# A change to a kernel

A Trainium2 kernel in raw Bass. Each change is traced through the code before it is run; then its result is given, and at the end why.

## The inputs

From the reference program:

~~~python
kernel_name = 'mk_decoder_preln_d2_seqx_r8_99a5a8'
~~~

The reference program's inputs, by name, type and shape:

~~~text
x: float32 [4, 256, 256]
ctx_2048: float32 [4, 256, 256]
itok_BxS_13_99985: int32 [4, 256]
L0_attn_Wqkv: float32 [256, 768]
L0_attn_Wo: float32 [256, 256]
L0_ffn_Wg: float32 [16, 256]
L0_ffn_W1: float32 [16, 176, 256]
L0_ffn_W3: float32 [16, 176, 256]
L0_ffn_W2: float32 [16, 256, 176]
L0_ffn_Ws1: float32 [352, 256]
L0_ffn_Ws3: float32 [352, 256]
L0_ffn_Ws2: float32 [256, 352]
L1_attn_w_qkv: float32 [768, 256]
L1_attn_w_proj: float32 [256, 256]
L1_ffn_w_gate: float32 [1024, 256]
L1_ffn_w_up: float32 [1024, 256]
L1_ffn_w_down: float32 [256, 1024]
L1_ffn_ln_weight: float32 [1024]
~~~

## The kernel

This version passes the check below. Parts that the changes do not touch are left out, as marked.

~~~python
from contextlib import ExitStack
import numpy as np
import concourse.bass as bass
from concourse import mybir
ALU = mybir.AluOpType
ACT = mybir.ActivationFunctionType
AX = mybir.AxisListType
F32 = mybir.dt.float32
F16 = mybir.dt.float16
BF16 = mybir.dt.bfloat16
I32 = mybir.dt.int32
U32 = mybir.dt.uint32
RADD = bass.bass_isa.ReduceOp.add
RMAX = bass.bass_isa.ReduceOp.max
P = 128
B, S, D = 4, 256, 256
T = B * S
KT = D // P
JT = S // P
# ... lines 20 to 59 left out
def is_mixed(it):
    return 2 <= it < ITS
W_COLS = KT * MOE_PAD
W_SLICE = W_COLS // B
HASH_ROW = 64
TERN = 2048
def max_bank(it, n):
    return 2 if is_mixed(it - 1) else MAX_BANKS[n % 3]
def exp_bank(it, n):
    return 2 if is_mixed(it) else 2 + 2 * (n % 2)
def back_bank(it):
    return 0 if is_mixed(it) else 1
# ... lines 72 to 79 left out
def constants():
# ... lines 81 to 86 left out
    th = np.outer(np.arange(S, dtype=np.float32), inv).astype(np.float32)
    cos, sin = np.cos(th).astype(np.float32), np.sin(th).astype(np.float32)
    c[:, C_COS:C_COS + 32] = np.repeat(cos, 2, axis=1).reshape(JT, P, HD).transpose(1, 0, 2).reshape(P, 32)
    s2 = np.stack([-sin, sin], axis=-1).reshape(S, HD)
# ... lines 91 to 107 left out
        self.sem, self.per = sem, per
    def at(self, turn, k):
        return turn * self.per + k
def decoder(nc, x, tok, w0, wg, ctxT, w1, w3, w2, tern, lnw, const, ident16, sel0, sel1, out):
    ctx = ExitStack()
    with ctx:
        cursor = [-(-nc.sbuf_base // 32) * 32]
        def sb(name, shape, dt, at=None):
# ... lines 116 to 126 left out
        id16 = sb("id16", [P, P], F16)
# ... lines 128 to 153 left out
        yah = sb("yah", [P, 3, KT, S], F16)
        yal = sb("yal", [P, 3, KT, S], F16)
        qTs, kTs = zip(*[(sb(f"qT{n}", [P, H // 2, S], F16), sb(f"kT{n}", [P, H // 2, S], F16)) for n in range(2)])
# ... lines 157 to 167 left out
        yTh = sb("yTh", [P, KT, S], F16)
        yTl = sb("yTl", [P, KT, S], F16)
# ... lines 170 to 178 left out
        mT = sb("mT", [P, S], BF16)
        oTs = sb("oTs", [P, 2, S], F32)
# ... lines 181 to 207 left out
        ctk = sb("ctk", [P, JT, P], F16)
        cT = sb("cT", [HASH_ROW + E1, T], F16)
# ... lines 210 to 244 left out
        fyT = sb("fyT", [P, 2, KT, S], F16, at=w_at + 45376)
        ps = ctx.enter_context(nc.psum_tensor("ps", [P, 8, 512], F32))
        def bank16(n, dt=F16):
            return ps[:, n, :].bitcast(dt)
# ... lines 249 to 289 left out
        st_a = sig("st_a", 2)
        st_d = sig("st_d", 2)
        s_max = sig("s_max", 6)
        mx_ok = sig("mx_ok", 12)
# ... lines 294 to 312 left out
        ctk_ok = sig("ctk_ok")
        lg_ex = sig("lg_ex")
        cw_T = sig("cw_T")
        cw_ok = sig("cw_ok")
# ... lines 317 to 347 left out
        for it in range(ITS):
# ... lines 349 to 353 left out
        for it in range(ITS):
# ... lines 355 to 358 left out
        for it in range(ITS):
# ... lines 360 to 363 left out
        def _(sp):
# ... lines 365 to 367 left out
            sp.dma_start(id16[:, :], ident16).then_inc(d_c.sem, 16)
# ... lines 369 to 393 left out
        def _(g):
# ... lines 395 to 441 left out
            g.memset(ctk[:, :, :], 1.0).then_inc(k_pool.sem, 1)
# ... lines 443 to 501 left out
        def _(pe):
            def turn32(src, ready, value, bank=7):
                pe.wait_ge(ready, value)
                for kt in range(KT):
                    for j in range(JT):
                        mm = pe.transpose(ps[:, bank, kt * S + j * P:kt * S + (j + 1) * P],
                                          src[:, j, kt * P:(kt + 1) * P], ident)
                mm.then_inc(fT.sem, 1)
            def turn16(src, ready, value):
                pe.wait_ge(ready.sem, value)
                for kt in range(KT):
                    for j in range(JT):
                        mm = pe.transpose(bank16(7)[:, kt * S + j * P:kt * S + (j + 1) * P],
                                          src[:, j, kt * P:(kt + 1) * P], id16[:, :])
# ... lines 516 to 522 left out
            def unit(n):
                first = 8 * (n // 3)
                return ([first + 2 * i for i in range(4)], P) if n % 3 == 0 else \
                       ([first + 4 * (n % 3 - 1) + 2 * i for i in range(2)], S)
            def stack(it, u):
                if u == 0:
                    pe.wait_ge(qk_st.sem, qk_st.at(it, 2))
                    pe.wait_ge(v_ok.sem, v_ok.at(it, 2))
                if u == 2:
                    pe.wait_ge(st_a.sem, st_a.at(it, 1))
                if u == 3:
                    pe.wait_ge(st_d.sem, st_d.at(it, 1))
                src = (qst, kst)[u % 2]
                for pair in range(4):
                    for j in range(JT):
                        h = 8 * (u // 2) + 2 * pair
                        mm = pe.transpose(bank16(6 + u % 2)[:, pair * S + j * P:pair * S + (j + 1) * P],
                                          src[:, j, h:h + 2, :].rearrange("p h c -> p (h c)"), id16[:, :])
                mm.then_inc(st_T.sem, 1)
            def scores_max(it, n):
                if it == ITS:
                    return
                qT, kT = qTs[it % 2], kTs[it % 2]
                if n % 3 == 0:
                    pe.wait_ge(st_a.sem, st_a.at(it, n // 3 + 1))
                    pe.wait_ge(st_d.sem, st_d.at(it, n // 3 + 1))
                if is_mixed(it - 1):
                    if n == 0:
                        pe.wait_ge(p_ok.sem, p_ok.at(it - 1, 12))
                    else:
                        pe.wait_ge(mx_ok.sem, mx_ok.at(it, 2 * n))
                elif n >= 3:
                    pe.wait_ge(mx_ok.sem, mx_ok.at(it, 2 * (n - 3) + 2))
                elif n < 2 and it:
                    pe.wait_ge(p_ok.sem, p_ok.at(it - 1, 10 + 2 * n))
                elif n == 2 and it:
                    pe.wait_ge(o_ok.sem, o_ok.at(it - 1, 2))
                tiles, width = unit(n)
                qt = 0 if n % 3 == 0 else 1
                first = max_bank(it, n)
                for par in range(2):
                    bank = ps[:, first + par, :].rearrange("p (h k) -> p h k", k=width)
                    pe.matmul(bank[:, :, width - P:width], idb[:, :], mask_qk[:, 0:len(tiles), :],
                              start=True, stop=False, skip_group_check=True)
                for i, h in enumerate(tiles):
                    for par in range(2):
                        r = 64 * par
                        mm = pe.matmul(ps[:, first + par, i * width:(i + 1) * width],
                                       qT[r:r + 48, h // 2, qt * P:(qt + 1) * P], kT[r:r + 48, h // 2, 0:width],
                                       start=False, stop=True, skip_group_check=True)
# ... lines 573 to 578 stand in the diff
                mm.then_inc(m_T.sem, 1)
            def scores_exp(it, n):
                qT, kT = qTs[it % 2], kTs[it % 2]
                back_by = 1 if is_mixed(it) else 2
                if n == 0:
                    pe.wait_ge(m_ok.sem, m_ok.at(it, 1))
                if n >= back_by:
                    pe.wait_ge(p_ok.sem, p_ok.at(it, 2 * (n - back_by) + 2))
                tiles, width = unit(n)
                kt, q0 = (1, P) if n % 3 == 0 else (0, 0)
                first = exp_bank(it, n)
                for par in range(2):
                    bank = ps[:, first + par, :].rearrange("p (h q) -> p h q", q=width)
                    pe.matmul(bank[:, :, 0:P], idb[:, :], mask_kq[:, 0:len(tiles), :],
                              start=True, stop=False, skip_group_check=True)
                for i, h in enumerate(tiles):
                    for part in range(2):
                        for par in range(2):
                            r = 64 * par
                            dst = ps[:, first + par, i * width:(i + 1) * width]
                            if part == 0:
                                pe.matmul(dst, selh[r:r + 48, h + par, :], mT[r:r + 48, q0:S],
                                          start=False, stop=False, skip_group_check=True)
                            else:
                                mm = pe.matmul(dst, kT[r:r + 48, h // 2, kt * P:(kt + 1) * P],
                                               qT[r:r + 48, h // 2, q0:S], start=False, stop=True, skip_group_check=True)
                mm.then_inc(s_exp.sem, 1)
            def values(it, grp):
                vt = vts[it % 2]
                at = (grp % 2) * S
                pe.wait_ge(p_ok.sem, p_ok.at(it, 6 * (grp // 2) + 4 + 2 * (grp % 2)))
                if grp == 0 and is_mixed(it) and it <= B:
                    pe.wait_ge(lg_d.sem, it)
                if grp == 2:
                    pe.wait_ge(oT_ok.sem, oT_ok.at(it, 1))
                    if is_mixed(it):
                        pe.wait_ge(o_ok.sem, o_ok.at(it, 1))
                for c in range(4):
                    pe.matmul(ps[32 * c:32 * c + 32, 0, at:at + S], vt[:, 0, 4 * grp + c, :],
                              pk0[:, grp % 2, c % 2, (c // 2) * S:(c // 2 + 1) * S],
                              start=True, stop=False, tile_position=(0, 32 * c), skip_group_check=True)
                for c in range(4):
                    i = 2 * (grp % 2) + c // 2
                    mm = pe.matmul(ps[32 * c:32 * c + 32, 0, at + P:at + S], vt[:, 1, 4 * grp + c, :],
                                   pk1[grp // 2][:, c % 2, i * P:(i + 1) * P],
                                   start=False, stop=True, tile_position=(0, 32 * c), skip_group_check=True)
                mm.then_inc(av_ok.sem, 1)
            def back(it, h):
                pe.wait_ge(oT_ok.sem, oT_ok.at(it, h + 1))
                if h:
                    pe.wait_ge(o_ok.sem, o_ok.at(it, 1))
                elif not is_mixed(it) and it:
                    pe.wait_ge(lg_d.sem, it)
                for grp in range(2):
                    for j in range(JT):
                        mm = pe.transpose(ps[:, back_bank(it), grp * S + j * P:grp * S + (j + 1) * P],
                                          oTs[:, grp, j * P:(j + 1) * P], ident)
                mm.then_inc(oo_ps.sem, 1)
            def first_turn(it):
                if it == ITS:
                    return
                if 1 < it <= B + 1:
                    pe.wait_ge(x_ok.sem, 2 * (it - 1))
                elif it > B + 1:
                    pe.wait_ge(f_lo.sem, f_turn["tail", it - B - 2] + 1)
                if it < B:
                    turn32(y, y_ok.sem, ln_turn["head", it] + 1)
                else:
                    turn16(qh, hq_ok, it - B + 1)
            def project(it, j):
                if it == ITS:
                    return
                if j == 0:
                    pe.wait_ge(f_lo.sem if it < B else q_ev.sem, (f_turn if it < B else q_turn)["head", it] + 1)
                    if it == B:
                        pe.wait_ge(tern_q.sem, 1)
                else:
                    pe.wait_ge(rope_ok.sem, rope_ok.at(it, 1))
                    pe.wait_ge(v_ok.sem, v_ok.at(it, 1))
                lh = lambda kt: yTh[:, kt, j * P:(j + 1) * P]
                ll = lambda kt: yTl[:, kt, j * P:(j + 1) * P]
                for bank, a, z in ((6, 0, 512), (7, 512, QKV)):
                    if it < B:
                        mm = three(ps[:, bank, 0:z - a], lh, ll, lambda kt: W(w0h, kt, a, z), lambda kt: W(w0l, kt, a, z))
                    else:
                        for kt in range(KT):
                            mm = pe.matmul(ps[:, bank, 0:z - a], lh(kt), wt0[:, kt * QKV + a:kt * QKV + z],
                                           start=(kt == 0), stop=(kt == 1))
# ... lines 667 to 675 stand in the diff
            def logits(b):
                pe.wait_ge(f_lo.sem, f_turn["router", b] + 1)
                s = slot_of("moe", b)
                for j in range(JT):
                    rows = slice(j * P, (j + 1) * P)
                    mm = three(ps[:, back_bank(b + 1), j * E0:(j + 1) * E0],
                               lambda kt: yah[:, s, kt, rows], lambda kt: yal[:, s, kt, rows],
                               lambda kt: WG(w0h, kt), lambda kt: WG(w0l, kt))
                mm.then_inc(lg_ok.sem, 1)
            def gate(n):
                kind, b, p = pair_of(n)
                if n:
                    if kind == "moe":
                        pe.wait_ge(e_hb.sem, n)
                    else:
                        pe.wait_ge(e_hc.sem, n)
                if p == 0:
                    pe.wait_ge(f_lo.sem, f_turn["router" if kind == "moe" else "tail", b] + 1)
                first_product(n, 0, gate_bank(n), e_a)
            def up(n):
                kind, b, p = pair_of(n)
                if kind == "moe":
                    if n:
                        pe.wait_ge(e_hc.sem, n)
                    first_product(n, 1, up_bank(n), e_b)
            def first_product(n, which, bank, ready):
                kind, b, p = pair_of(n)
                s = slot_of(kind, b)
                for par in range(tiles_of(n)):
                    for m, (a, c) in enumerate(((0, 0), (0, 1), (1, 0))):
                        for kt in range(KT):
                            w = (wh, wl)[a][which][:, kt * MOE_PAD + (2 * p + par) * P:kt * MOE_PAD + (2 * p + par + 1) * P] \
                                if kind == "moe" else (ch, cl)[a][:, p, kt, par * P:(par + 1) * P]
                            mm = pe.matmul(ps[:, bank, par * S:(par + 1) * S], w, (yah, yal)[c][:, s, kt, :],
                                           start=(m == 0 and kt == 0), stop=(m == 2 and kt == KT - 1))
                mm.then_inc(ready.sem, 1)
            def spread(n):
                kind, b, p = pair_of(n)
                if kind == "moe":
                    pe.wait_ge(e_sil.sem, n + 1)
                rows = slice(0, 33) if kind == "moe" else slice(HASH_ROW, HASH_ROW + E1)
                for par in range(tiles_of(n)):
                    mm = pe.matmul(ps[:, spread_bank(n), par * S:(par + 1) * S],
                                   sels[rows, (2 * p + par) * P:(2 * p + par + 1) * P],
                                   cT[rows, b * S:(b + 1) * S], start=True, stop=True)
                mm.then_inc(e_c.sem, 1)
            def down(n):
# ... lines 723 to 729 left out
                for par in range(last + 1):
                    for j in range(JT):
                        for a, c in ((0, 0), (0, 1), (1, 0)):
                            w = (wh, wl)[c][2][:, (2 * p + par) * D:(2 * p + par + 1) * D] if kind == "moe" else \
                                (ch, cl)[c][:, p, par, :]
                            mm = pe.matmul(ps[:, 1, j * D:(j + 1) * D],
                                           (hh, hl)[a][:, n % 2, par * S + j * P:par * S + (j + 1) * P], w,
# ... lines 737 to 752 left out
            def phase_a(it):
                routes = 1 <= it <= B
# ... lines 755 to 766 left out
                if routes:
                    router_norm_turned(it - 1)
                ups(it, 1)
                scores_exp(it, 2)
                outs(it, 1)
                if it + 1 >= B:
                    project(it + 1, 0)
                gates(it, 2)
                if routes:
                    logits(it - 1)
                values(it, 0)
                ups(it, 2)
                scores_exp(it, 3)
                outs(it, 2)
                values(it, 1)
                gates(it, 3)
                ups(it, 3)
                back(it, 0)
                project(it + 1, 1)
                scores_exp(it, 4)
                outs(it, 3)
                gates(it, 4)
                scores_exp(it, 5)
                ups(it, 4)
                outs(it, 4)
                values(it, 2)
                gates(it, 5)
                if it + 1 < ITS:
                    stack(it + 1, 0)
                    stack(it + 1, 1)
                ups(it, 5)
                if it + 1 < ITS:
                    stack(it + 1, 2)
                    stack(it + 1, 3)
                outs(it, 5)
                values(it, 3)
                scores_max(it + 1, 0)
                gates(it, 6)
                back(it, 1)
                ups(it, 6)
                scores_max(it + 1, 1)
                outs(it, 6)
            def phase_b0(it):
                gates(it, 7)
                turn32(o, o_ok.sem, o_ok.at(it, 2))
# ... lines 812 to 823 stand in the diff
                               lambda kt: yTl[:, kt, j * P:(j + 1) * P], lambda kt: WO(w0h, kt), lambda kt: WO(w0l, kt))
                mm.then_inc(att_ok.sem, 1)
                gates(it, 8)
                scores_max(it + 1, 3)
                ups(it, 8)
                outs(it, 8)
                turn16(qq, q_ok, it + 1)
                gates(it, 9)
                scores_max(it + 1, 4)
                ups(it, 9)
                if it == 0:
                    pe.wait_ge(c_done.sem, 1)
                pe.wait_ge(q_ev.sem, q_turn["context", it] + 1)
                for j in range(JT):
                    for kt in range(KT):
                        mm = pe.matmul(ps[:, 6 + j, kt * D:(kt + 1) * D], yTh[:, kt, j * P:(j + 1) * P],
                                       c8[:, it, kt, :], start=True, stop=True)
# ... lines 841 to 846 stand in the diff
                maxima_turned(it + 1)
                gates(it, 11)
                ups(it, 11)
                outs(it, 11)
                gates(it, 12)
                ups(it, 12)
                outs(it, 12)
                outs(it, 13)
            def phase_b1(it):
                b = it - B
                gates(it, 7)
                scores_max(it + 1, 2)
                ups(it, 7)
# ... lines 860 to 868 stand in the diff
                    for kt in range(KT):
                        mm = pe.matmul(ps[:, 6, j * D:(j + 1) * D], yTh[:, kt, j * P:(j + 1) * P],
                                       wt0[:, 1536 + kt * D:1536 + (kt + 1) * D], start=(kt == 0), stop=(kt == 1))
                mm.then_inc(att_ok.sem, 1)
                ups(it, 8)
                scores_max(it + 1, 4)
                outs(it, 8)
                gates(it, 9)
# ... lines 877 to 882 stand in the diff
                ups(it, 10)
                turn32(yr, y_ok.sem, ln_turn["tail", b] + 1)
                outs(it, 10)
                gates(it, 11)
                ups(it, 11)
                outs(it, 11)
                gates(it, 12)
                ups(it, 12)
                outs(it, 12)
                outs(it, 13)
            pe.wait_ge(d_c.sem, 32)
            W = lambda t, kt, a, z: t[:, kt * QKV + a:kt * QKV + z]
            WO = lambda t, kt: t[:, 1536 + kt * D:1536 + (kt + 1) * D]
            WG = lambda t, kt: t[:, 2048 + kt * E0:2048 + (kt + 1) * E0]
            first_turn(0)
            pe.wait_ge(w0_lo.sem, 1)
            project(0, 0)
            project(0, 1)
            pe.wait_ge(t_ok.sem, 1)
            for n in range(2 * B):
                mm = pe.transpose(bank16(5)[0:E1, n * P:(n + 1) * P], toh[:, n, :], id16[:, :])
            mm.then_inc(t_T.sem, 1)
            for u in range(4):
                stack(0, u)
            pe.wait_ge(k_dve.sem, 1)
            pe.wait_ge(k_pool.sem, 3)
            pe.wait_ge(cw_ok.sem, 1)
            for n in range(6):
                scores_max(0, n)
            maxima_turned(0)
            for it in range(B):
                if it == 2:
                    pe.wait_ge(wst_lo.sem, 3 * B)
                    pe.wait_ge(d_sel.sem, 48)
                phase_a(it)
                phase_b0(it)
            for it in range(B, ITS):
                phase_a(it)
                phase_b1(it)
            pe.wait_ge(f_lo.sem, 4 * B)
            for k in range(HASH_PAIRS):
                gates(ITS, k)
                outs(ITS, k)
            outs(ITS, HASH_PAIRS)
# ... lines 927 to 939 left out
            def rounded_turned(b):
                pe.wait_ge(q_ok.sem, 2 * B + b + 1)
                for kt in range(KT):
                    for j in range(JT):
                        mm = pe.transpose(bank16(6)[:, kt * S + j * P:kt * S + (j + 1) * P],
                                          qq[:, j, kt * P:(kt + 1) * P], id16[:, :])
# ... lines 946 to 975 left out
        def _(act):
            first_cols = KT * QKV
            def split_hi(kind, b, dst, bank=7):
                act.wait_ge(fT.sem, f_turn[kind, b] + 1)
                act.activation(dst, ps[:, bank, :].rearrange("p (k t) -> p k t", k=KT), ACT.Copy).then_inc(f_hi.sem, 1)
            def quantised(kind, b):
                act.wait_ge(q_T.sem, q_turn[kind, b] + 1)
                act.activation(yTh[:, :, :], bank16(7)[:, 0:KT * S].rearrange("p (k t) -> p k t", k=KT),
                               ACT.Copy).then_inc(q_ev.sem, 1)
# ... lines 985 to 988 left out
                elif older is not None:
                    act.wait_ge(e_a.sem, pairs_upto(*older))
                split_hi("router" if kind == "moe" else "tail", b, yah[:, slot_of(kind, b), :, :], bank)
            def stacks(it, j):
                if it == ITS:
                    return
                act.wait_ge(rope_ok.sem, rope_ok.at(it, j + 1))
                q = rr[:, j, 0:D].rearrange("p (h c) -> p h c", h=H)
                k = rr[:, j, D:2 * D].rearrange("p (h c) -> p h c", h=H)
                act.activation(vts[it % 2][:, j, :, 0:HD], ps[:, 7, 0:D].rearrange("p (h c) -> p h c", h=H), ACT.Copy,
                               scale=1.0 if it < B else scalh[:, it % 2, j:j + 1]).then_inc(v_ok.sem, 1)
                for slot in range(2):
                    act.activation(qst[:, j, :, slot * HD:(slot + 1) * HD], q, ACT.Copy)
                    last = act.activation(kst[:, j, :, 2 * slot * HD:(2 * slot + 1) * HD], k, ACT.Copy)
                last.then_inc(qk_hi.sem, 1)
            def turned_queries(it, u):
                if it == ITS:
                    return
                act.wait_ge(st_T.sem, st_T.at(it, 2 * u + 1))
                act.activation(qTs[it % 2][:, 4 * u:4 * u + 4, :], bank16(6)[:, :].rearrange("p (a t) -> p a t", a=4),
                               ACT.Copy).then_inc(st_a.sem, 1)
            def maxima_high(it):
                act.wait_ge(mx_ok.sem, mx_ok.at(it, 12))
                for j in range(JT):
                    last = act.activation(mtok[:, j, :, 0:H], nmx[:, j, None, :].to_broadcast([P, 2, H]), ACT.Copy)
                last.then_inc(m_hi.sem, 1)
            def maxima_turned(it):
                act.wait_ge(m_T.sem, m_T.at(it, 1))
                act.activation(mT[:, :], bank16(0, BF16)[:, 0:S], ACT.Copy).then_inc(m_ok.sem, 1)
            def exponentials(it, n):
                act.wait_ge(s_exp.sem, s_exp.at(it, n + 1))
                if n > 3:
                    act.wait_ge(av_ok.sem, av_ok.at(it, n - 3))
                for par in range(2):
                    dst = pk1[n // 3][:, par, :] if n % 3 == 0 else pk0[:, n % 3 - 1, par, :]
                    act.activation(dst, ps[:, exp_bank(it, n) + par, :], ACT.Exp,
                                   scale=float(HD) ** -0.5).then_inc(p_ok.sem, 1)
            def first_turn(it):
                if it < B:
                    split_hi("head", it, yTh[:, :, :])
                elif it < ITS:
                    quantised("head", it)
            def router_exp(b):
                act.wait_ge(lg_d.sem, b + 1)
# ... lines 1033 to 1039 stand in the diff
                    act.wait_ge(c_done.sem, 1)
                    act.wait_ge(c_lo.sem, 1)
                act.activation(wh[n][:, b * W_SLICE:(b + 1) * W_SLICE], stage[:, n, :], ACT.Copy).then_inc(wst_hi.sem, 1)
            def magnitudes(n):
                act.wait_ge(d_ts.sem, 16 * (n + 1))
                cuts = (0, 768, 1536, 2048) if n == 0 else (0, 1024, 2048)
                for i, (a, z) in enumerate(zip(cuts, cuts[1:])):
                    if n or i:
                        act.wait_ge(abs_ok.sem, i + (2 * n + 1 if n else 0))
                    act.activation(absj[:, 0:z - a], tstage[:, a:z], ACT.Abs,
                                   accum_out=asum[:, i:i + 1]).then_inc(abs_ok.sem, 1)
            def silu_of(n):
                act.wait_ge(e_a.sem, n + 1)
                if n >= 2:
                    act.wait_ge(e_lo.sem, n - 1)
                w = tiles_of(n) * S
                act.activation(hs[:, n % 2, 0:w], ps[:, gate_bank(n), 0:w], ACT.Silu).then_inc(e_sil.sem, 1)
            def high_of(n):
                act.wait_ge(e_hc.sem, n + 1)
                if n >= 2:
                    act.wait_ge(e_dn.sem, n - 1)
                w = tiles_of(n) * S
                act.activation(hh[:, n % 2, 0:w], hs[:, n % 2, 0:w], ACT.Copy).then_inc(e_hi.sem, 1)
            def sil(it, k):
                if k < MIXED.get(it, (0, 0))[1]:
                    silu_of(MIXED[it][0] + k)
            def high(it, k):
                if k < MIXED.get(it, (0, 0))[1]:
                    high_of(MIXED[it][0] + k)
            def phase_a(it):
                routes = 1 <= it <= B
                exponentials(it, 0)
                sil(it, 0)
                if it + 1 < B:
                    first_turn(it + 1)
                exponentials(it, 1)
                high(it, 0)
                if it + 1 >= B:
                    first_turn(it + 1)
                if routes:
                    experts_hi("moe", it - 1, 0)
                if it == 1:
                    slices(1, 2)
                sil(it, 1)
                exponentials(it, 2)
                high(it, 1)
                if it < 2:
                    slices(2 * it, 0)
                sil(it, 2)
                if routes:
                    router_exp(it - 1)
                exponentials(it, 3)
                high(it, 2)
                stacks(it + 1, 0)
                if it < 2:
                    slices(2 * it, 1)
                sil(it, 3)
                exponentials(it, 4)
                high(it, 3)
                sil(it, 4)
                stacks(it + 1, 1)
                exponentials(it, 5)
                high(it, 4)
                turned_queries(it + 1, 0)
                sil(it, 5)
                turned_queries(it + 1, 1)
                high(it, 5)
                if it < 2:
                    slices(2 * it, 2)
                if it == 1:
                    slices(3, 0)
                if it == 2:
                    magnitudes(0)
                if it > B:
                    if it - B + 1 < 4:
                        magnitudes(it - B + 1)
                sil(it, 6)
                high(it, 6)
            def phase_b0(it):
# ... lines 1119 to 1126 stand in the diff
                quantised("context", it)
                high(it, 8)
                if it < 2:
# ... lines 1130 to 1135 stand in the diff
                high(it, 10)
                if it == 3:
                    magnitudes(1)
                sil(it, 11)
                high(it, 11)
                sil(it, 12)
                high(it, 12)
            def phase_b1(it):
                b = it - B
# ... lines 1145 to 1156 stand in the diff
                sil(it, 10)
                experts_hi("hash", b, 7)
                high(it, 10)
                sil(it, 11)
                high(it, 11)
                sil(it, 12)
                high(it, 12)
            act.wait_ge(d_wqkv.sem, 16)
            act.activation(w0h[:, 0:first_cols], w0s[:, 0:first_cols], ACT.Copy).then_inc(w0_hi.sem, 1)
            first_turn(0)
            act.wait_ge(d_w0.sem, 32)
            act.activation(w0h[:, first_cols:], w0s[:, first_cols:], ACT.Copy).then_inc(w0_hi.sem, 1)
            act.wait_ge(k_pool.sem, 3)
            stacks(0, 0)
            stacks(0, 1)
            act.wait_ge(t_T.sem, 1)
            act.activation(cT[HASH_ROW:HASH_ROW + E1, :], bank16(5)[0:E1, 0:T], ACT.Copy).then_inc(cw_ok.sem, 1)
            for u in range(2):
                turned_queries(0, u)
            maxima_high(0)
            maxima_turned(0)
            for it in range(B):
                phase_a(it)
                phase_b0(it)
            for it in range(B, ITS):
                phase_a(it)
                phase_b1(it)
            for k in range(HASH_PAIRS):
                sil(ITS, k)
                high(ITS, k)
            def rounded_turned(b):
                act.wait_ge(q_T.sem, 3 * B + b + 1)
                act.activation(fyT[:, b % 2, :, :], bank16(6)[:, 0:KT * S].rearrange("p (k t) -> p k t", k=KT),
                               ACT.Copy).then_inc(q_ev.sem, 1)
            def silu(t, c):
                b, j = divmod(t, 2)
                u = 2 * t + c
                act.wait_ge(f_gu.sem, f_gu.at(u, 1))
                act.activation(fs[:, j, c * 512:(c + 1) * 512], ps[:, 2 * (u % 2), :], ACT.Silu,
                               scale=gg[:, b % 2, 0, j:j + 1]).then_inc(f_sil.sem, 1)
            def squares(t):
                j = t % 2
                act.wait_ge(f_h.sem, f_h.at(t, 2))
                act.activation(fsq[:, j, :], fh[:, j, :], ACT.Square, scale=float(INNER) ** -0.5,
                               accum_out=ssq[:, j:j + 1]).then_inc(f_sq.sem, 1)
            def down(t):
                for c in range(2):
                    act.wait_ge(f_qT.sem, f_qT.at(t, c + 1))
                    act.activation(fqT[:, t % 2, 4 * c:4 * c + 4, :], ps[:, 4 + c, :].rearrange("p (c t) -> p c t", c=4),
                                   ACT.Copy, bias=-ROUND).then_inc(f_ev.sem, 1)
# ... lines 1207 to 1222 left out
        def _(dve):
# ... lines 1224 to 1325 left out
            def turned_keys(it, u):
# ... lines 1327 to 1329 left out
                dve.tensor_copy(kTs[it % 2][:, 4 * u:4 * u + 4, :],
                                bank16(7)[:, :].rearrange("p (a t) -> p a t", a=4)).then_inc(st_d.sem, 1)
            def maximum(it, n):
# ... lines 1333 to 1336 left out
                heads, width = (4, P) if n % 3 == 0 else (2, S)
                for par in range(2):
                    dve.tensor_reduce(nmx[:, int(n % 3 > 0), first + par:first + 2 * heads:2],
                                      ps[:, max_bank(it, n) + par, :].rearrange("p (h k) -> p h k", k=width),
                                      AX.X, ALU.max, negate=True).then_inc(mx_ok.sem, 1)
# ... lines 1342 to 1410 left out
            def router_experts(b):
                for j in range(JT):
                    last = TT(cw[:, j, :].rearrange("p (g e) -> p g e", g=4), prob[:, j, :].rearrange("p (g e) -> p g e", g=4),
                              gs[:, j, :, None].to_broadcast([P, 4, 4]), ALU.mult)
                link(last)
                for j in range(JT):
                    last = TT(mk[:, j, 0:E0].rearrange("p (g e) -> p g e", g=4), cw[:, j, :].rearrange("p (g e) -> p g e", g=4),
                              gs1[:, j, :, None].to_broadcast([P, 4, 4]), ALU.add)
                link(last)
                for j in range(JT):
                    last = dve.max(tt[:, j, :], mk[:, j, 0:E0])
                link(last)
                link(dve.tensor_copy(tt[:, :, 4:8], mk[:, :, 16:20]))
                for j in range(JT):
                    last = dve.match_replace(mr[:, j, :], tt[:, j, :], mk[:, j, :], 0.0)
                link(last)
                link(TT(cw[:, :, :], mk[:, :, 0:E0], mr[:, :, 0:E0], ALU.subtract))
                link(dve.tensor_copy(ctk[:, :, 0:E0], cw[:, :, :]))
                TT(ctk[:, :, E0:2 * E0], cw[:, :, :], ctk[:, :, 0:E0], ALU.subtract).then_inc(ctk_ok.sem, 1)
            def times_up(n):
# ... lines 1431 to 1433 left out
                w = tiles_of(n) * S
                TT(hs[:, n % 2, 0:w], hs[:, n % 2, 0:w], ps[:, up_bank(n), 0:w], ALU.mult).then_inc(e_hb.sem, 1)
            def times_share(n):
                dve.wait_ge(e_hb.sem, n + 1)
                dve.wait_ge(e_c.sem, n + 1)
                w = tiles_of(n) * S
                TT(hs[:, n % 2, 0:w], hs[:, n % 2, 0:w], ps[:, spread_bank(n), 0:w], ALU.mult).then_inc(e_hc.sem, 1)
            def low_of(n):
                dve.wait_ge(e_hi.sem, n + 1)
                w = tiles_of(n) * S
# ... lines 1444 to 1458 left out
            def phase_a(it):
                routes = 1 <= it <= B
                if it == 0:
                    first_weights_low(1)
                if routes:
# ... lines 1464 to 1469 left out
                if routes:
# ... lines 1471 to 1475 left out
                    context_scaled()
                low(it, 0)
                hb(it, 1)
                if routes:
                    experts_lo("moe", it - 1, 0)
                hc(it, 1)
                if routes:
                    router_scores(it - 1)
                if it + 1 >= B:
                    queries_keys(it + 1, 0)
                low(it, 1)
                hb(it, 2)
                if it == 0:
                    context_rounded(0)
                    context_rounded(1)
                turned(it, 0)
                hc(it, 2)
                if routes:
                    router_groups(it - 1)
                low(it, 2)
                normal(it, 0)
                hb(it, 3)
                queries_keys(it + 1, 1)
                hc(it, 3)
                low_parts(it + 1, 0)
                low(it, 3)
                hb(it, 4)
                if it == 0:
                    context_rounded(2)
                low_parts(it + 1, 1)
                hc(it, 4)
                turned_keys(it + 1, 0)
                low(it, 4)
                hb(it, 5)
                if it == 6:
                    experts_added("hash", 0)
                turned_keys(it + 1, 1)
                if it == 0:
                    context_rounded(3)
                turned(it, 1)
                hc(it, 5)
                maximum(it + 1, 0)
                normal(it, 1)
# ... lines 1519 to 1526 stand in the diff
            def ending(it):
                hb(it, 11)
                hc(it, 11)
                low(it, 11)
                hb(it, 12)
                hc(it, 12)
                low(it, 12)
                if it in MIXED:
                    if it < 2 + B:
                        experts_added("moe", it - 2)
                    elif it == 6:
                        experts_added("hash", 1)
                    else:
                        experts_added("hash", 2)
                if 2 <= it < ITS - 2:
                    moments_of("head", it + 2)
            xj = lambda b: xs[:, 2 * b:2 * b + 2, :]
            blocks = lambda t: t[:, :, :, :].rearrange("p e k (n c) -> p (e k n) c", n=2)
            def phase_b0(it):
                b = it
                split_lo("output", b, yTl[:, :, :], yTh[:, :, :])
                hb(it, 7)
                maximum(it + 1, 2)
                hc(it, 7)
                dve.wait_ge(att_ok.sem, b + 1)
                TT(xj(b), xj(b), ps[:, 6, :].rearrange("p (j d) -> p j d", j=JT), ALU.add).then_inc(x_ok.sem, 1)
                dve.wait_ge(x_ok.sem, 2 * b + 1)
                moments_of("context", b)
                low(it, 7)
                maximum(it + 1, 3)
                normalised("context", b)
                four = lambda t: t[:, :, :].rearrange("p j (k c) -> p (j k) c", k=KT)
                link(dve.tensor_reduce(am[:, 0:4], four(y), AX.X, ALU.max, apply_absolute_value=True))
                link(TS(sf[:, 0:4], am[:, 0:4], 1e-4, None, ALU.max))
                TS(sd[:, 0:4], sf[:, 0:4], 1.0 / FP8_MAX, None, ALU.mult)
                link(dve.reciprocal(ri[:, 0:4], sf[:, 0:4]))
                link(TS(sc[:, 0:4], ri[:, 0:4], FP8_MAX, None, ALU.mult))
                link(TT(four(cf), four(y), sc[:, 0:4, None].to_broadcast([P, 4, P]), ALU.mult))
                to_e4m3(qq[:, :, :].rearrange("p j d -> p (j d)"), cf[:, :, :].rearrange("p j d -> p (j d)"),
                        rA[:, :], rB[:, :]).then_inc(q_ok.sem, 1)
                hb(it, 8)
                hc(it, 8)
                if b < B - 2:
                    moments_of("head", b + 2)
                low(it, 8)
                maximum(it + 1, 4)
# ... lines 1573 to 1578 stand in the diff
                low(it, 9)
                maxima_low(it + 1)
                if b < B - 2:
                    first_norm(b + 2)
                hb(it, 10)
                dve.wait_ge(xa_ok.sem, b + 1)
                scaled = rr[:, :, :].rearrange("p j (k n c) -> p (j k n) c", k=KT, n=2)
                link(TT(scaled, ps[:, 6:8, :].rearrange("p j (k n c) -> p (j k n) c", k=KT, n=2),
                        cmb[:, :, :, :].rearrange("p j k n -> p (j k n)")[:, :, None].to_broadcast([P, 8, P]), ALU.mult))
                link(TT(xj(b), xj(b), rr[:, :, 0:D], ALU.add))
                TT(xj(b), xj(b), rr[:, :, D:2 * D], ALU.add).then_inc(x_ok.sem, 1)
                dve.wait_ge(x_ok.sem, 2 * b + 2)
                hc(it, 10)
                low(it, 10)
                ending(it)
            def phase_b1(it):
                b = it - B
                int8(o, [(scal[:, :], 1)])
                hb(it, 7)
                maximum(it + 1, 2)
                hc(it, 7)
                low(it, 7)
                maximum(it + 1, 3)
                dve.wait_ge(att_ok.sem, it + 1)
                for j in range(JT):
                    last = dve.scalar_tensor_tensor(tile_of(b, j), ps[:, 6, j * D:(j + 1) * D], scal[:, j:j + 1],
                                                    tile_of(b, j), ALU.mult, ALU.add)
                last.then_inc(xt_ok.sem, 1)
                hb(it, 8)
                dve.wait_ge(xt_ok.sem, b + 1)
                moments_of("tail", b)
                maximum(it + 1, 4)
# ... lines 1611 to 1616 stand in the diff
                low(it, 9)
                maxima_low(it + 1)
                hb(it, 10)
                hc(it, 10)
                experts_lo("hash", b, 7)
                low(it, 10)
                ending(it)
            dve.wait_ge(d_x.sem, 16)
            moments_of("head", 0)
            constants_made()
            normalised("head", 0, y, False)
            first_weights_low(0)
            first_low(0)
            queries_keys(0, 0)
            token_experts()
            context_amax()
            queries_keys(0, 1)
            for j in range(JT):
                low_parts(0, j)
            for u in range(2):
                turned_keys(0, u)
            maximum(0, 0)
            dve.wait_ge(d_rest.sem, 16)
            moments_of("head", 1)
            for n in range(1, 6):
                maximum(0, n)
            maxima_low(0)
            first_norm(1)
            for it in range(B):
                phase_a(it)
                phase_b0(it)
            for it in range(B, ITS):
                phase_a(it)
                phase_b1(it)
            def rounded_norm(b):
                normalised("ffn", b)
                int8(y, [(gg[:, b % 2, 0, :], 2), (gg[:, b % 2, 1, :], 3)])
            def ffn_norm(b):
                moments_of("ffn", b)
                rounded_norm(b)
            dve.wait_ge(t_scale.sem, 4)
            for k in range(HASH_PAIRS):
                hb(ITS, k)
                if k == 0:
# ... lines 1661 to 1711 left out
def kernel(x, ctx_2048, itok_BxS_13_99985, L0_attn_Wqkv, L0_attn_Wo, L0_ffn_Wg, L0_ffn_W1, L0_ffn_W3, L0_ffn_W2,
# ... lines 1713 to 1743 left out
    out = nc.dram_tensor("out_x", (B, S, D), F32, kind="ExternalOutput").ap()
# ... lines 1745 to 1747 left out
~~~

## The check

Each version is built for the chip and then run in the instruction-level simulator with its race detector on. The run must end, and the outputs must be finite and agree with the reference within bounds. A version can fail by a data race, a semaphore race, a deadlock, NaN or inf, wrong values, a read of memory that it has not written, or a refusal by the build. The simulator fills memory that was never written with NaN and refuses most reads of bytes that still belong to an earlier tile.

## Change 1, to the kernel above

~~~diff
--- before.py
+++ after.py
@@ -573,6 +573,8 @@
                 mm.then_inc(s_max.sem, 1)
             def maxima_turned(it):
                 pe.wait_ge(m_lo.sem, m_lo.at(it, 1))
+                if 2 <= it <= B + 1:
+                    pe.wait_ge(cw_ok.sem, it)
                 for j in range(JT):
                     mm = pe.transpose(bank16(0, BF16)[:, j * P:(j + 1) * P],
                                       mtok[:, j, :, :].rearrange("p a c -> p (a c)"), idb[:, :])
@@ -667,9 +669,8 @@
                 mm.then_inc(qkv_ok.sem, 1)
             def router_turned(it):
                 pe.wait_ge(ctk_ok.sem, it)
-                pe.wait_ge(st_a.sem, st_a.at(it + 1, 2))
-                for j in range(JT):
-                    mm = pe.transpose(bank16(6)[:, j * P:(j + 1) * P], ctk[:, j, :], id16[:, :])
+                for j in range(JT):
+                    mm = pe.transpose(bank16(0)[:, j * P:(j + 1) * P], ctk[:, j, :], id16[:, :])
                 mm.then_inc(cw_T.sem, 1)
             def router_norm_turned(b):
                 turn32(yr, y_ok.sem, ln_turn["router", b] + 1, bank=0)
@@ -812,12 +813,8 @@
                 ups(it, 7)
                 scores_max(it + 1, 2)
                 outs(it, 7)
-                if it:
-                    router_turned(it)
                 pe.wait_ge(f_lo.sem, f_turn["output", it] + 1)
-                if it:
-                    pe.wait_ge(cw_ok.sem, it + 1)
-                else:
+                if it == 0:
                     pe.wait_ge(w0_lo.sem, 2)
                 for j in range(JT):
                     mm = three(ps[:, 6, j * D:(j + 1) * D], lambda kt: yTh[:, kt, j * P:(j + 1) * P],
@@ -841,6 +838,8 @@
                 mm.then_inc(xa_ok.sem, 1)
                 outs(it, 9)
                 scores_max(it + 1, 5)
+                if it:
+                    router_turned(it)
                 gates(it, 10)
                 ups(it, 10)
                 outs(it, 10)
@@ -860,9 +859,6 @@
                 turn16(qq, q_ok, it + 1)
                 outs(it, 7)
                 scores_max(it + 1, 3)
-                if b == 0:
-                    router_turned(it)
-                    pe.wait_ge(cw_ok.sem, it + 1)
                 gates(it, 8)
                 pe.wait_ge(q_ev.sem, q_turn["output", b] + 1)
                 for j in range(JT):
@@ -877,6 +873,8 @@
                 scores_max(it + 1, 5)
                 ups(it, 9)
                 outs(it, 9)
+                if b == 0:
+                    router_turned(it)
                 if it + 1 < ITS:
                     maxima_turned(it + 1)
                 gates(it, 10)
@@ -1033,7 +1031,7 @@
                 act.activation(lex[:, :, :], lgt[:, :, :], ACT.Exp).then_inc(lg_ex.sem, 1)
             def router_turned(b):
                 act.wait_ge(cw_T.sem, b + 1)
-                act.activation(cT[0:33, b * S:(b + 1) * S], bank16(6)[0:33, 0:S], ACT.Copy).then_inc(cw_ok.sem, 1)
+                act.activation(cT[0:33, b * S:(b + 1) * S], bank16(0)[0:33, 0:S], ACT.Copy).then_inc(cw_ok.sem, 1)
             def slices(b, n):
                 act.wait_ge(d_wst[n].sem, 16 * b + 16)
                 if b == 1 and n == 0:
@@ -1119,8 +1117,6 @@
                 sil(it, 7)
                 split_hi("output", it, yTh[:, :, :])
                 high(it, 7)
-                if it:
-                    router_turned(it - 1)
                 if it < 2:
                     slices(2 * it + 1, 0 if it == 0 else 1)
                 sil(it, 8)
@@ -1130,6 +1126,8 @@
                     slices(2 * it + 1, 1 if it == 0 else 2)
                 sil(it, 9)
                 high(it, 9)
+                if it:
+                    router_turned(it - 1)
                 maxima_high(it + 1)
                 sil(it, 10)
                 maxima_turned(it + 1)
@@ -1145,12 +1143,12 @@
                 sil(it, 7)
                 quantised("output", b)
                 high(it, 7)
-                if b == 0:
-                    router_turned(it - 1)
                 sil(it, 8)
                 high(it, 8)
                 sil(it, 9)
                 high(it, 9)
+                if b == 0:
+                    router_turned(it - 1)
                 if it + 1 < ITS:
                     maxima_high(it + 1)
                     maxima_turned(it + 1)
@@ -1519,8 +1517,6 @@
                 low(it, 5)
                 hb(it, 6)
                 maximum(it + 1, 1)
-                if routes:
-                    router_experts(it - 1)
                 hc(it, 6)
                 low(it, 6)
                 dve.wait_ge(o_ok.sem, o_ok.at(it, 2))
@@ -1573,6 +1569,8 @@
                 for j in range(JT):
                     last = TT(cmb[:, j, :, :], sd[:, 2 * j:2 * j + 2, None].to_broadcast([P, KT, 2]), csw[:, b, :, :], ALU.mult)
                 link(last)
+                if b:
+                    router_experts(b - 1)
                 hb(it, 9)
                 hc(it, 9)
                 maximum(it + 1, 5)
@@ -1611,6 +1609,8 @@
                 hc(it, 8)
                 normalised("tail", b, yr, False)
                 low(it, 8)
+                if b == 0:
+                    router_experts(it - 1)
                 hb(it, 9)
                 maximum(it + 1, 5)
                 hc(it, 9)
~~~

### Trace

1. The diff in order.
- PE `maxima_turned(it)`: adds `cw_ok >= it` for it 2 to 5. It writes PSUM bank 0.
- PE `router_turned`: drops the `st_a` wait; its target moves from bank 6 to bank 0; it still reads `ctk` and signals `cw_T`.
- PE `phase_b0`: `router_turned(it)` and the `cw_ok` wait leave the place before the output projection (bank 6).
- PE `phase_b0`: `router_turned(it)` goes after `scores_max(it + 1, 5)`.
- PE `phase_b1`: for b == 0 the same move, to after `scores_max(it + 1, 5)` and `outs(it, 9)`.
- ACT `router_turned`: reads bank 0 into `cT`, signals `cw_ok`.
- ACT `phase_b0` and `phase_b1`: the call moves to just before `maxima_high(it + 1)`.
- DVE: `router_experts` leaves `phase_a` and goes before `hb(it, 9)` in both later phases; it writes `ctk` and signals `ctk_ok`.

2. The semaphore counts. `cw_ok` gets 1 from the token copy at the start. ACT `router_turned(0)` runs at it = 1 and makes it 2; `router_turned(1)` at it = 2 makes it 3; `router_turned(3)` at it = 4 makes it 5. `maxima_turned(2)` waits for 2, `maxima_turned(5)` for 5. `ctk_ok` is 1 after `router_experts(0)` at it = 1, where PE waits for 1; it is 4 at it = 4, where PE waits for 4. The counts agree.

3. Is there a cycle? On DVE `router_experts` precedes `hb(it, 9)`, `hc(it, 9)` and `maximum(it + 1, 5)`. On PE `scores_max(it + 1, 5)` needs at most `mx_ok` for unit 4, and `maximum(it + 1, 4)` stands before `router_experts` on DVE in both phases. Then PE waits on `ctk_ok`, which DVE raises without needing a later PE instruction. ACT `router_turned` waits on `cw_T` and precedes `maxima_high(it + 1)`, as PE `router_turned` precedes `maxima_turned(it + 1)`. The printed order shows no cycle.

4. Does bank 6 lose protection? The dropped `st_a.at(it + 1, 2)` marks ACT's read of bank 6 in `turned_queries(it + 1, 1)`. The output projection still waits `f_lo ... f_turn["output", it] + 1`. ACT issues `split_hi("output", ...)` after `turned_queries`; the skill gives ScalarE's queue as strict FIFO, though issue order alone is not completion. A completion wait exists too: `scores_max(it + 1, 3)` waits `st_a` at 2, but that is issued after the projection in `phase_b0`. At it = 0 the kernel never called `router_turned`, so the projection there relies on the `f_lo` chain alone. The chain behind `f_lo` passes through a later ACT instruction (`f_hi`), so the earlier read on the same FIFO engine had been drained first; the projection is not the weak place.

5. Who used bank 0 before the new transposes? `values` writes bank 0, `back` does when mixed, and `turn32(o, o_ok.sem, o_ok.at(it, 2))` earlier in `phase_b0` waits until these results have been taken out. The remaining user is `scores_max`, through `max_bank(it, n)`: `2 if is_mixed(it - 1) else MAX_BANKS[n % 3]`.

6. Which banks does `MAX_BANKS[2]` name? The constant's line is left out, but the waits constrain it. `scores_max` for n = 0 waits `p_ok` 10, the end of exponentials unit 4, in banks 2 and 3 (`2 + 2 * (n % 2)`). For n = 1 it waits `p_ok` 12, unit 5, banks 4 and 5. For n = 2 it waits `o_ok.at(it - 1, 2)`, the end of the attention output, which lies in bank 0 (`values`) and bank 1 (`back_bank` unmixed). Banks 6 and 7 do not fit: at the start `stack(0, 2)` and `stack(0, 3)` fill them, and `scores_max(0, 2)` runs before any wait for the second half of `st_a` or `st_d`, which comes only at n = 3. Three rotating pairs with reuse after three units (`n >= 3` waits `mx_ok` for n - 3) thus give 2-3, 4-5 and 0-1. Units 2 and 5 use banks 0 and 1 when the previous iteration is unmixed.

7. The trip it = 1 in `phase_b0`. `is_mixed(1)` is false since `2 <= it` fails, so `max_bank(2, 5)` is `MAX_BANKS[2]`, first bank 0. PE issues `scores_max(2, 5)`, after `mx_ok.at(2, 6)` (unit 2 read), writing banks 0 and 1. Immediately next is `if it: router_turned(it)`, with only `pe.wait_ge(ctk_ok.sem, it)`, value 1, and then transposes into `bank16(0)[:, 0:128]` and `[:, 128:256]`, the first 512 bytes of bank 0.

8. The reader is DVE `maximum(2, 5)`: `tensor_reduce` of `ps[:, max_bank(it, n) + par, :]`, par 0 being all of bank 0, signalling `mx_ok`. Does `ctk_ok` imply that it has finished? In DVE `phase_b0(1)` the new `router_experts(0)` stands before `hb(it, 9)`, `hc(it, 9)` and `maximum(it + 1, 5)`. So `ctk_ok` can reach 1 before the reduce is even issued. No `mx_ok` wait for unit 5 stands before the transposes; `maxima_turned(2)` has such an order through `m_lo`, but comes later.

9. The consequence: the PE transposes and the DVE read of bank 0 are unordered. The transposes can overwrite scores before the reduce reads them, or hit the bank together with it. The skill's PSUM page says TensorE write against VectorE access of one bank and quadrant is a collision that the hardware does not arbitrate. ACT's copy in `router_turned(0)` waits only on `cw_T`, so its bank 0 read also overlaps the DVE reduce with no order.

10. The other trips. At it = 2 and 3 the previous iteration of `scores_max(it + 1, 5)` is mixed, so it sits in banks 2 and 3 and misses bank 0. At it = 4, `is_mixed(4)` holds if ITS exceeds 4, which `range(B, ITS)` supports. The `cw_ok` wait in `maxima_turned` orders ACT's read of bank 0 before the next transposes. `cT` is ready before the first later `spread` by the same wait in PE order. Whether scratch of `router_experts` shares bytes with other tiles is in left-out lines.

11. Weighing: counts and cycles close. The conflict on bank 0 at it = 1, between `router_turned(1)` on PE and `maximum(2, 5)` on DVE, is left with no ordering on any schedule; it rests on the `MAX_BANKS` inference of step 6. Wrong maxima could follow, but the unordered access is met first. The forecast is a data race in PSUM bank 0.

Verdict before the run: it fails with a data race (chance of passing: 6 in 100).

### Result

The version failed with a data race.

~~~text
PsumBankConflict: PSUM bank conflict (core 0): PE WRITE(ps) and the earlier DVE READ(ps) both use PSUM bank 0, partitions 0-31, and nothing orders them: the earlier instruction is DVE instruction #226 and engine PE is only synchronized with DVE instructions through #225.
Prior Instruction I-6945 : DVE TensorReduce wait:S[s_max]>=18 out=[dt.float32@nmx_103_set+28:[[32, 128], [2, 2]]] in=[dt.float32@ps_set:[[4096, 128], [256, 2], [1, 256]]] op=AluOpType.max axis=AxisListType.X negate=True  update:S[mx_ok]++1
Current Instruction I-1236 :  PE Matmult wait:S[ctk_ok]>=1 out=[dt.float16@ps_set:[[8192, 128], [1, 128]]] in=[dt.float16@id16_51_set:[[128, 128], [1, 128]], dt.float16@ctk_134_set:[[256, 128], [1, 128]]] start_tensor_calc=True stop_tensor_calc=True is_transpose=True tile_size=(128, 128) tile_position=(0, 0) 
~~~

## Trying a fix

Steps 7 to 9 found it: DVE #226, waiting `s_max` 18 (3 × 6), is `maximum(2, 5)`; I-1236 waits only `ctk_ok` 1, reaching #225. The moved `router_turned` needs that reduce's completion, so wait `mx_ok.at(it + 1, 12)` inside it, covering both callers and ACT's copy through `cw_T`.

~~~diff
--- before.py
+++ after.py
@@ -670,4 +670,5 @@
             def router_turned(it):
                 pe.wait_ge(ctk_ok.sem, it)
+                pe.wait_ge(mx_ok.sem, mx_ok.at(it + 1, 12))
                 for j in range(JT):
                     mm = pe.transpose(bank16(0)[:, j * P:(j + 1) * P], ctk[:, j, :], id16[:, :])
~~~

At it = 1 the wait is for 36, the second increment of `maximum(2, 5)`, so its bank 0 read ends before the transposes. No cycle shows: `scores_max(it + 1, 5)` and the calls for pair 9 precede the wait on PE in both phases. The main risk left is scratch of `router_experts`, whose inputs now live longer; its placement is in left-out lines, and a shared byte there could still give wrong values. Chance of passing: 77 in 100.

The patched version passed the check.

The run confirms that the conflict on bank 0 is gone and that no cycle or shared scratch byte breaks the simulated run; nothing was run on a chip. The patch cures the fault at it = 1, but adds more order than needed: for it = 2 to 4 the maxima of `scores_max(it + 1, 5)` lie in banks 2 and 3, so bank 0 does not need the added wait there.

## Why change 1 failed

The rule is the Trainium skill's on PSUM: a TensorE write and a VectorE access to one bank and quadrant are not arbitrated, so a semaphore has to separate them. The earlier kernel put these transposes in bank 6 and waited `st_a.at(it + 1, 2)`, so the maxima's bank was not touched.

A chip could take `PSUM_COLLISION` or reduce overwritten scores (not run).

The trace in hindsight. The forecast was right, by the true cause; steps 6 to 8 decided it. Step 5 is false where it calls `scores_max` the remaining user of bank 0: `router_norm_turned` (`bank=0`), `maxima_turned` and, in mixed iterations, `logits` (`back_bank(b + 1)`) write it too; the verdict does not rest on that list. Step 6 inferred the left-out `MAX_BANKS`; the message confirms bank 0 for unit 5. Step 4 rested on ACT's earlier read being finished once a later ACT instruction signals; no conflict on bank 6 is reported, and the patched version keeps that code, which settles it for the simulator only. Step 9's second overlap, ACT's copy against the same reduce, was not reported by itself; the patch closes it too, because `cw_T` now follows `mx_ok` 36. The passing run also bears out step 3 on cycles, with the added wait in place.

To carry over. When a PSUM write is moved to another bank and another place in the order, list the last readers of the new bank in every iteration kind, and check that the write's wait is raised after those reads rather than by an earlier instruction on the same reading engine.
